# A change to a kernel

A Trainium2 kernel in raw Bass. Each change is traced through the code before it is run; then its result is given, and at the end why.

## The inputs

From the reference program:

~~~python
kernel_name = 'mk_flamingo_gated_d2_seqx_r8_ba0e2f'
~~~

The reference program's inputs, by name, type and shape:

~~~text
x: float32 [8, 56, 128]
ctx_1024: float32 [8, 1500, 128]
g_xattn: float32 [2]
g_ffn: float32 [2]
L0_ffn_w_q: float32 [128, 1024]
L0_ffn_keys: float32 [8, 32, 2, 64]
L0_ffn_w_down: float32 [8192, 128]
L0_ffn_w_up: float32 [8192, 128]
L1_xattn_Wq: float32 [128, 128]
L1_xattn_bq: float32 [128]
L1_xattn_Wk: float32 [128, 128]
L1_xattn_bk: float32 [128]
L1_xattn_Wv: float32 [128, 128]
L1_xattn_bv: float32 [128]
L1_xattn_Wo: float32 [128, 128]
L1_xattn_bo: float32 [128]
L1_ffn_W_router: float32 [128, 8]
L1_ffn_b_router: float32 [8]
L1_ffn_W1: float32 [8, 128, 512]
L1_ffn_b1: float32 [8, 512]
L1_ffn_W2: float32 [8, 512, 128]
L1_ffn_b2: float32 [8, 128]
~~~

## The kernel

This version passes the check below. Parts that the changes do not touch are left out, as marked.

~~~python
from contextlib import ExitStack
import concourse.bass as bass
from concourse import mybir
ALU = mybir.AluOpType
ACT = mybir.ActivationFunctionType
AX_X = mybir.AxisListType.X
F32 = mybir.dt.float32
BF16 = mybir.dt.bfloat16
F16 = mybir.dt.float16
I32 = mybir.dt.int32
U32 = mybir.dt.uint32
P = 128
BIG = 1.0e20
EPS = 1.0e-5
def view(ap, dims, offset=0):
    return bass.AP(tensor=ap.tensor, offset=ap.offset + offset, ap=[list(ap.ap[0])] + dims)
def build_gated_layers(nc, x_T, ctx_T, ctx_nat, g_xattn, g_ffn, weights, fold_w, w_tab, W1, W2, out):
    NB, NJ, D = out.shape
    NI = ctx_T.shape[1] // NB
    TOK = NB * NJ
    LB = P // NB
    C = 100
    NS = NI // C
    assert NS * C == NI and NS < LB and D == P
    BS = LB * (NJ + NS - 2)
    assert NI <= 2048
    STEPS = NJ + NS - 1
    PADJ = NS - 1
    JW = NJ + PADJ
    SLOT = C + 1
    OFF = float(NS * SLOT + 1)
    NEVER = 4096.0
    assert 2 * LB * SLOT - OFF <= 2048
    PIECE = 500
    NPIECE = NI // PIECE
    SPP = PIECE // C
    PAIRS = NB // 2
    UN = NPIECE * PAIRS
    J64 = P // 2
    SQ_RING, D_RING = 3, 3
    TB = 5
    NTB = STEPS // TB
    assert NTB * TB == STEPS
    KRING = 4
    STORES = 8
    VALUE_BANKS = (0, 1, 4, 5, 6, 7)
    EARLY_VALUES = 16
    DT_STEPS = PIECE // C
    NHK, NK = 8, 32
    FOLD = fold_w.shape[1] // 3 * 2
    NH = 16
    DH = D // NH
    HQ = NH * NJ
    NCH = -(-NI // P)
    VT, VTW = NH // 2, 2 * DH + 1
    VW = VT * VTW
    UNITS = NH // 2 * NPIECE
    PRODUCTS = ((0, 0), (1, 0), (2, 0), (0, 2), (0, 1), (1, 1))
    NPR = len(PRODUCTS) * 2 * DH
    KPIECE = 375
    KPB = NI // KPIECE
    NKP = NB * KPB
    KBANKS = (4, 5, 6, 7)
    KEYS_OF_CHUNK = [0, 1] + 7 * [3] + 5 * [2]
    KEY_STEPS = [range(sum(KEYS_OF_CHUNK[:k]), sum(KEYS_OF_CHUNK[:k + 1])) for k in range(NTB)]
    assert KPIECE * KPB == NI and KRING == len(KBANKS) and NKP == sum(KEYS_OF_CHUNK)
    MAXROW_AT = 10
    LEAD = 4
    DUE = [min(3 * (g + 1), 2 * (g + 1) + LEAD, (NB - 1) * UNITS) for g in range(NB * NCH)]
    assert all(DUE[b * NCH + MAXROW_AT - 1] >= (b + 1) * UNITS for b in range(NB - 1))
    NE, F = W1.shape[0], W1.shape[2]
    FC = F // P
    TT = TOK // 4
    CUT = 3 * TT
    LN_COLS = ((0, TOK),) + 3 * ((0, CUT), (CUT, TOK))
    LN_BANK = (0, 0, 7, 0, 3, 0, 3)
    PAIR_COLS = ((0, 2 * NJ), (2 * NJ, TOK))
    CODES = [(k * TB, TB) for k in range(NTB - 1)] + [(STEPS - TB, TB - 1), (STEPS - 1, 1)]
    NCODES = len(CODES)
    TILES = (range(3), range(3, 4))
    assert CUT % NJ == 0
    with ExitStack() as ctx:
        def sb(name, shape, dt=F32):
            return ctx.enter_context(nc.sbuf_tensor(name, shape, dt))
        def sem(name):
            return ctx.enter_context(nc.semaphore(name))
        banks = ctx.enter_context(nc.psum_tensor("banks", [P, 8, 512], F32))
        ps = [banks[:, i, :] for i in range(8)]
        ctxT = sb("ctxT", [P, NB * NI])
        N_DIST, N_NAT, N_JUMP, N_R = NB * BS + P, 4 * NS * D, NJ * C, (STEPS + 1) * SLOT
# ... lines 91 to 95 left out
        N_B = TB * C
        NVALS = NCH * NB * VW + 32
# ... lines 98 to 100 left out
        KQW = -(-3 * KPIECE // 2)
# ... lines 102 to 106 left out
        NW = NS * D
# ... lines 108 to 114 left out
        R = arena[:, o_R:]
        mring = work[:, 0:2 * N_B]
        dts = work[:, 2 * N_B:4 * N_B]
# ... lines 118 to 125 left out
        def later(rows, n, dt=F32):
            nonlocal taken
            words = n if dt == F32 else -(-n // 2)
            ap = work[0:rows, taken:taken + words]
            taken += words
            assert taken <= 10 * N_B + TB * SLOT
            return ap if dt == F32 else ap.bitcast(dt)
# ... lines 133 to 141 left out
        ident = sb("ident", [P, P])
        wts = sb("wts", [P, weights.shape[1]])
        at = 0
        def weight(n):
            nonlocal at
            at += n
            return wts[:, at - n:at]
# ... lines 149 to 153 left out
        key_parts = nc.dram_tensor("key_parts", (NB, 3, P, NI), BF16, kind="Internal").ap()
        G = 2 * DH
# ... lines 156 to 170 left out
        ZW = STEPS + 1
        zt = mring[:, 0:NB * ZW].rearrange("p (b j) -> p b j", b=NB)
        hit_at = mring[:, NB * ZW:NB * ZW + 2 * SLOT]
        EB = work[0:C, 6 * N_B:6 * N_B + NB * ZW // 2].bitcast(F16).rearrange("c (b j) -> c b j", b=NB)
        assert NB * ZW + 2 * SLOT <= 2 * N_B and NB * ZW <= 2 * N_B
        EDGES = NJ + 1
# ... lines 177 to 184 left out
        U = work[:, 8 * N_B:8 * N_B + NB // 2 * D].rearrange("p (t d) -> p t d", d=D)
# ... lines 186 to 202 left out
        SUM_BANK = (6, 7, 5, 4)
# ... lines 204 to 219 left out
        KPW = NH // 2 * NI // 2
        kp_words = [ctxT[:, 0:KPW], ctxT[:, KPW:2 * KPW], arena[:, o_kp:o_kp + KPW]]
        KP = [w.bitcast(BF16).rearrange("p (m i) -> p m i", m=NH // 2) for w in kp_words]
        assert o_kp + 4 * NHK * 2 * D <= o_R + N_R and KPW <= 4 * NHK * 2 * D
        QP = arena[:, o_att + 2 * HQ:o_att + 6 * HQ].bitcast(BF16).rearrange(
# ... lines 225 to 227 left out
        QS = later(P, 3 * 2 * TOK, BF16).rearrange("p (x n) -> p x n", x=3)
# ... lines 229 to 233 left out
        both = arena[:, o_att + 6 * HQ:o_att + 6 * HQ + 8 * NJ]
# ... lines 235 to 241 left out
        OAB = QS.rearrange("p x n -> p (x n)").bitcast(F32)[:, 0:2 * TOK].rearrange("p (a n) -> p a n", a=2)
# ... lines 243 to 284 left out
        s_dist = sem("distances_ready")
        s_dt = sem("distances_by_lane")
        s_dtc = sem("distances_by_lane_copied")
        s_scan = sem("column_scanned")
# ... lines 289 to 376 left out
        def piece(a, u):
            n, g = u // PAIRS, u % PAIRS
            return a.rearrange("p (b i) -> p b i", b=NB)[:, 2 * g:2 * g + 2, n * PIECE:(n + 1) * PIECE]
        def rises_of(k):
            o = N_B - C if k == NCODES - 1 else 0
            return rises[:, o:o + CODES[k][1] * C]
        def left_of(k):
            return left_last[:, :] if k == NCODES - 1 else left[k % 2][:, 0:CODES[k][1] * C]
# ... lines 385 to 392 left out
            def store_keys(n):
                sp.wait_ge(s_kx[2], n + 1)
                i = n % KPB * KPIECE
                sp.dma_start(key_parts[n // KPB, :, :, i:i + KPIECE].rearrange("x p i -> p x i"),
                             kq[n % STORES]).then_inc(s_kd[n % STORES], 16)
# ... lines 398 to 409 left out
            def load_key_parts(b):
                for c, (kx, _) in enumerate(PRODUCTS):
                    if b < 2 and c >= 2:
                        sp.wait_ge(s_kpl[b][c % 2], 16 * (c // 2))
                    sp.dma_start(KP[b % 3][c:NPR:len(PRODUCTS), :, :],
                                 key_parts[b, kx].rearrange("(m r) i -> r m i", r=2 * DH)
                                 ).then_inc(s_kpl[b % 3][c % 2], 16)
# ... lines 417 to 434 left out
        def _(pool):
            n = 0
            def done(ins):
                nonlocal n
                n += 1
                ins.then_inc(s_pool, 1)
            done(nc.gpsimd.memset(ident[:, :], 0.0))
            done(nc.gpsimd.iota(pidx[:, :], [[1, 1]], base=0, channel_multiplier=1))
            done(nc.gpsimd.memset(first[:, :], 0.0))
# ... lines 444 to 446 left out
            done(nc.gpsimd.iota(rowc2[:, :], [[2 * SLOT, NS]], base=2 - int(OFF), channel_multiplier=2,
                                allow_small_or_imprecise_dtypes=True))
            pool.wait_ge(s_pool, n)
            done(nc.gpsimd.affine_select(out=ident[:, :], in_=ident[:, :], compare_op=ALU.not_equal, fill=1.0,
                                         base=0, pattern=[[-1, P]], channel_multiplier=1))
            done(nc.gpsimd.affine_select(out=first[:, :], in_=first[:, :], compare_op=ALU.not_equal, fill=1.0,
                                         base=0, pattern=[[-LB, NB]], channel_multiplier=1))
            bv_ = blk[:, :].rearrange("p (b s) -> p b s", s=LB)
            done(nc.gpsimd.affine_select(out=bv_, in_=bv_, compare_op=ALU.is_ge, fill=0.0,
                                         base=0, pattern=[[-LB, NB], [0, LB]], channel_multiplier=1))
            pool.wait_ge(s_pool, n)
            nc.gpsimd.affine_select(out=bv_, in_=bv_, compare_op=ALU.is_ge, fill=0.0,
                                    base=LB - 1, pattern=[[LB, NB], [0, LB]], channel_multiplier=-1
                                    ).then_inc(s_const, 1)
            s_t = s_tabs
            done2 = lambda ins: ins.then_inc(s_t, 1)
            pool.wait_ge(s_lane32, 1)
            done2(nc.gpsimd.tensor_scalar(mk[:, 0:1], l32[:, :], float(DH), None, ALU.is_lt))
            done2(nc.gpsimd.tensor_scalar(mk2[:, :], l32[:, :], float(2 * DH), None, ALU.is_lt))
            pool.wait_ge(s_t, 2)
            done2(nc.gpsimd.tensor_tensor(mk[:, 1:2], mk2[:, :], mk[:, 0:1], ALU.subtract))
            done2(nc.gpsimd.tensor_scalar(mku[:, :], mk2[:, :], -1.0, 1.0, ALU.mult, ALU.add))
            pool.wait_ge(s_dt, NTB)
            for r in range(STORES):
                pool.wait_ge(s_kd[r], 16 * len(range(r, NKP, STORES)))
            vt = vals[:, 0:NCH * NB * VW].rearrange("p (c g w) -> p c g w", g=VT, w=VTW)
            nc.gpsimd.memset(vt[:, :, :, 2 * DH], 1.0).then_inc(s_vz, 1)
            nc.gpsimd.memset(vals[:, NCH * NB * VW:], 0.0).then_inc(s_vz, 1)
            nc.gpsimd.memset(vt[:, NCH - 1::NCH, 0, 0:32 - VTW], 0.0).then_inc(s_vz, 1)
            pool.wait_ge(s_hit, 1)
            nc.gpsimd.memset(U, 0.0).then_inc(s_laid, 1)
            nc.gpsimd.tensor_copy(rows16x, rowc2[:, :].unsqueeze(2).broadcast_to([C, NS, EDGES])).then_inc(s_laid, 1)
            pool.wait_ge(s_ebc, 2)
            done2(nc.gpsimd.iota(kiota, [[0, 2 * NHK], [1, NK]], base=-NK, channel_multiplier=0,
                                 allow_small_or_imprecise_dtypes=True))
            for t in range(4):
                pool.wait_ge(s_idx, t + 1)
                for h in range(NHK):
                    c = t * NHK + h
                    nc.gpsimd.indirect_dma_start(
                        out=gath[:, t, h, :], out_offset=None, in_=w_tab[:, :],
                        in_offset=bass.IndirectOffsetOnAxis(ap=idx[:, c:c + 1], axis=0)).then_inc(s_gath[t], 16)
            pool.wait_ge(s_t, 5)
            done2(nc.gpsimd.memset(QP[NPR:P, :, :, :], 0.0))
            pool.wait_ge(s_t, 6)
            done2(nc.gpsimd.memset(sel, 0.0))
            done2(nc.gpsimd.memset(identb, 0.0))
            pool.wait_ge(s_t, 8)
            selv = sel.rearrange("p (t m) -> p t m", m=32)
            done2(nc.gpsimd.affine_select(out=selv, in_=selv, compare_op=ALU.not_equal, fill=1.0, base=-2 * DH,
                                          pattern=[[-32, 4], [0, 32]], channel_multiplier=1))
            done2(nc.gpsimd.affine_select(out=identb, in_=identb, compare_op=ALU.not_equal, fill=1.0, base=0,
                                          pattern=[[-1, P]], channel_multiplier=1))
            pool.wait_ge(s_t, 10)
            pool.wait_ge(s_ex, NB // 2)
            nc.gpsimd.memset(ctxT[NPR:P, 0:2 * KPW], 1.0 + 0x3F80 / 2.0 ** 23).then_inc(s_one, 1)
            pool.wait_ge(s_otok, 4)
            pool.wait_ge(s_one, 1)
            nc.gpsimd.memset(kp_words[2][NPR:P, :], 1.0 + 0x3F80 / 2.0 ** 23).then_inc(s_one, 1)
            pool.wait_ge(s_one, 2)
            nc.gpsimd.iota(eiota[:, :, :], [[0, 4], [1, NE]], base=-NE, channel_multiplier=0,
                           allow_small_or_imprecise_dtypes=True).then_inc(s_et, 1)
            nc.gpsimd.memset(sele, 0.0).then_inc(s_et, 1)
            for part in range(3):
                pool.wait_ge(s_et, 2 + part)
                nc.gpsimd.affine_select(out=sele, in_=sele, compare_op=ALU.not_equal, fill=1.0, base=-part * NE,
                                        pattern=[[-1, NE], [0, P]], channel_multiplier=1).then_inc(s_et, 1)
            pool.wait_ge(s_t, 10)
            steps = 0
            def step(ins):
                nonlocal steps
                steps += 1
                ins.then_inc(s_nst, 1)
                pool.wait_ge(s_nst, steps)
            half = lambda i: nd[:, i, :]
            for b in range(NB - 1):
                pool.wait_ge(s_dnc, b + 1)
                step(nc.gpsimd.tensor_tensor(
                    masked[:, :].rearrange("p (x m q) -> p x m q", m=2, q=NJ),
# ... lines 526 to 530 left out
                nc.gpsimd.tensor_tensor(half(1), half(1), mku[:, 0:1].broadcast_to([P, 2 * NJ]), ALU.add
                                        ).then_inc(s_ndm, 1)
                pool.wait_ge(s_rcp, b + 1)
                step(nc.gpsimd.tensor_tensor(half(0), half(0), half(1), ALU.mult))
                nc.gpsimd.tensor_tensor(OAB[:, :, b * NJ:(b + 1) * NJ], half(0).rearrange("p (a q) -> p a q", a=2),
# ... lines 536 to 538 left out
        def _(act):
# ... lines 540 to 543 left out
            def squares(u):
                act.wait_ge(s_ctx[u], 16)
                if u >= SQ_RING:
                    act.wait_ge(s_dot, u - SQ_RING + 1)
                nc.scalar.activation(sqT[:, u % SQ_RING, :, :], piece(ctxT, u), ACT.Square).then_inc(s_sq, 1)
            def dist_of(u):
                n, g = u // PAIRS, u % PAIRS
                act.wait_ge(s_turn, u + 1)
                nc.scalar.activation(view(dist[:, :], [[JW, SPP], [BS, 2], [1, NJ]], 2 * g * BS + n * SPP * JW + PADJ),
                                     view(ps[2 + 4 * (u % 2)][0:C, :], [[P, SPP], [J64, 2], [1, NJ]]), ACT.Sqrt
                                     ).then_inc(s_dist, 1)
            squares(0)
            act.wait_ge(s_mw, 1)
            for i, (lo, hi) in enumerate(PAIR_COLS):
                act.wait_ge(s_var, i + 1)
                nc.scalar.activation(rstd[:, lo:hi], ps[i][:, lo:hi], ACT.Sqrt, bias=epsc[:, 0:1]).then_inc(s_std, 1)
            squares(1)
            squares(2)
            def lane_distances(q):
                act.wait_ge(s_dt, q + 1)
                if q >= 2:
                    act.wait_ge(s_scan, DT_STEPS * (q - 1))
                nc.scalar.activation(dts[:, (q % 2) * PIECE:(q % 2 + 1) * PIECE], ps[q % 2][:, 0:PIECE],
                                     ACT.Copy).then_inc(s_dtc, 1)
            def key_step(n):
                if n < NKP:
                    act.wait_ge(s_kp, n + 1)
                    if n >= STORES:
                        act.wait_ge(s_kd[n % STORES], 16 * (n // STORES))
                    nc.scalar.activation(kq[n % STORES][:, 0, :], ps[KBANKS[n % KRING]][:, 0:KPIECE], ACT.Identity,
                                         bias=cols[:, 1:2]).then_inc(s_kx[0], 1)
                for x in (1, 2):
                    m = n - x
                    if 0 <= m < NKP:
                        act.wait_ge(s_kr[x - 1], m + 1)
                        nc.scalar.activation(kq[m % STORES][:, x, :], ps[KBANKS[m % KRING]][:, 0:KPIECE], ACT.Identity,
                                             bias=cols[:, 1:2]).then_inc(s_kx[x], 1)
            def rise_signs(k):
                act.wait_ge(s_rise, k + 1)
                if k >= 1:
                    act.wait_ge(s_nv, min(k, NTB - 1))
                nc.scalar.activation(rises_of(k), rise[k % 2][:, 0:CODES[k][1] * C], ACT.Sign).then_inc(s_sgn, 1)
            for u in range(UN):
                if u % PAIRS == 1 and u > 1:
                    lane_distances(u // PAIRS - 1)
                dist_of(u)
                if u + SQ_RING < UN:
                    squares(u + SQ_RING)
            lane_distances(2)
            rise_signs(0)
            act.wait_ge(s_w, 16)
            key_step(0)
            lane_distances(3)
            for k in range(2, NTB):
                for i in KEY_STEPS[k]:
                    key_step(i)
                    if i == KEY_STEPS[k][0]:
                        rise_signs(k - 1)
                if k + 2 < NTB:
                    lane_distances(k + 2)
            rise_signs(NTB - 1)
            rise_signs(NTB)
            for n in range(NKP, NKP + 2):
                key_step(n)
# ... lines 608 to 611 left out
            for n in range(NCH // 4 * NB):
                b, i = n // (NCH // 4), n % (NCH // 4)
                act.wait_ge(s_vp, n + 1)
                tail = NI - (NCH - 1) * P if i == NCH // 4 - 1 else P
                for r, c0, c1 in ((P, 0, 4),) if tail == P else ((P, 0, 3), (tail, 3, 4)):
                    dst = vals[0:r, (b * NCH + 4 * i + c0) * VW:(b * NCH + 4 * i + c1) * VW].rearrange(
# ... lines 618 to 623 left out
            def path_sums(g):
                act.wait_ge(s_ex, g + 1)
                for par in range(2):
                    nc.scalar.activation(U[64 * par:64 * par + NJ, g, :], ps[SUM_BANK[g]][64 * par:64 * par + NJ, 0:D],
                                         ACT.Copy).then_inc(s_u, 1)
            for step in range(2):
                act.wait_ge(s_fold, step + 1)
                nc.scalar.activation(fold[:, :], ps[3], ACT.Copy).then_inc(s_fold_sb, 1)
            for g in range(NB // 2):
                path_sums(g)
            def deviation(k):
                lo, hi = LN_COLS[k]
                act.wait_ge(s_var, k)
                nc.scalar.activation(rstd[:, lo:hi], ps[LN_BANK[k]][:, lo:hi], ACT.Sqrt, bias=epsc[:, 0:1]
                                     ).then_inc(s_std, 1)
            for part, tiles in enumerate(TILES):
                act.wait_ge(s_xnk, part + 1)
                t0, t1 = tiles[0], tiles[-1] + 1
                nc.scalar.activation(x_tok[:, t0:t1, :], ps[4 + part][0:TT, t0 * D:t1 * D].rearrange(
                    "p (t d) -> p t d", d=D), ACT.Copy).then_inc(s_xnc, 1)
            act.wait_ge(s_sq2, 1)
            nc.scalar.activation(ssq[:, :], ssq[:, :], ACT.Sqrt, bias=epsc[0:TT, 0:1], scale=1.0 / D
                                 ).then_inc(s_dtok, 1)
            def gelu(t):
                if t == 0:
                    act.wait_ge(s_rtok, 1)
                act.wait_ge(s_hcol, t + 1)
                nc.scalar.activation(hcol[:, t, :], hcol[:, t, :], ACT.Gelu, scale=rtok[:, t:t + 1]
                                     ).then_inc(s_gelu, 1)
# ... lines 653 to 656 left out
            def maxima_rows(b):
                act.wait_ge(s_nmt, b + 1)
                nc.scalar.activation(QP[NPR:NPR + 3, :, b, :], maxrows[b % 2], ACT.Copy).then_inc(s_nmc, 1)
            def head_sums(b):
                act.wait_ge(s_pv, NCH * (b + 1))
                if b >= 1:
                    act.wait_ge(s_ob, b)
                nc.scalar.activation(Osb.rearrange("p a m q -> p (a m q)"), ps[6 + b % 2][:, 0:4 * NJ], ACT.Copy
                                     ).then_inc(s_oc, 1)
            def denominators(b):
                act.wait_ge(s_den, b + 1)
                nc.scalar.activation(both[:, 4 * NJ:8 * NJ], ps[6 + b % 2][:, 256:256 + 4 * NJ], ACT.Copy
                                     ).then_inc(s_dnc, 1)
            def query_rows(half, m, bank):
                act.wait_ge(s_ql, half * NH // 2 + m + 1)
                nc.scalar.activation(QP[0:NPR, m, half * NB // 2:(half + 1) * NB // 2, :],
                                     ps[bank][0:NPR, 0:TOK].rearrange("p (b n) -> p b n", n=2 * NJ), ACT.Copy
                                     ).then_inc(s_qpa, 1)
# ... lines 675 to 701 left out
            def hidden(i):
                act.wait_ge(s_h, i + 1)
                if i >= 4:
                    act.wait_ge(s_yu, i - 3)
                nc.scalar.activation(hT[:, i % 4, :], ps[5 + i % 2][:, 0:TOK], ACT.Relu, bias=b1s[:, i:i + 1]
                                     ).then_inc(s_hc, 1)
# ... lines 708 to 713 left out
            act.wait_ge(s_wtT, 1)
            nc.scalar.activation(wT, ps[2].bitcast(BF16)[0:3 * NE, 0:TOK], ACT.Copy).then_inc(s_wtc, 1)
            for e in range(NE):
                if e + 1 < NE:
                    hidden(FC * (e + 1))
                act.wait_ge(s_wb, e + 1)
                if e >= 2:
                    act.wait_ge(s_yc, e - 1)
                nc.scalar.activation(wBs[:, e % 2, :], ps[3 + e % 2][:, 0:TOK], ACT.Copy).then_inc(s_wbc, 1)
                if e + 1 < NE:
                    for i in range(1, FC):
# ... lines 725 to 729 left out
        def _(ve):
            n = 0
            def link(ins):
                nonlocal n
                n += 1
                ins.then_inc(s_dve, 1)
                ve.wait_ge(s_dve, n)
# ... lines 737 to 766 left out
            def centre(k):
                lo, hi = LN_COLS[k]
                ve.wait_ge(s_mean, k)
                link(nc.vector.tensor_tensor(xc[:, lo:hi], xT[:, lo:hi], ps[LN_BANK[k]][:, lo:hi], ALU.subtract))
                nc.vector.tensor_tensor(xsq[:, lo:hi], xc[:, lo:hi], xc[:, lo:hi], ALU.mult).then_inc(s_cen, 1)
            def scale(k):
                lo, hi = LN_COLS[k]
                ve.wait_ge(s_std, k)
                link(nc.vector.reciprocal(rstd[:, lo:hi], rstd[:, lo:hi]))
                nc.vector.tensor_tensor(xnT[:, lo:hi], xc[:, lo:hi], rstd[:, lo:hi], ALU.mult).then_inc(s_xn, 1)
# ... lines 777 to 796 left out
            ve.wait_ge(s_bb, 1)
            nc.vector.tensor_copy(bbc[:, :], ps[7][:, 0:PAIRS]).then_inc(s_bbe, 1)
            ve.wait_ge(s_bbe, 1)
            def d2_of(u):
                ve.wait_ge(s_dot, u + 1)
                if u >= D_RING:
                    ve.wait_ge(s_turn, u - D_RING + 1)
                g = u % PAIRS
                nc.vector.tensor_scalar(sd[:, u % D_RING, :], ps[4 + u % 2][:, 0:PIECE], bbc[:, g:g + 1], 0.0,
                                        ALU.add, ALU.max).then_inc(s_d2, 1)
# ... lines 807 to 809 left out
                def add_alignment(part):
                    t0, t1 = TILES[part][0], TILES[part][-1] + 1
                    ve.wait_ge(s_uT, part + 1)
                    x4 = xT[:, :].rearrange("p (t a j) -> p t a j", a=2, j=NJ)[:, t0:t1, :, :]
                    nc.vector.scalar_tensor_tensor(
                        out=x4, in0=ps[(3, 6)[part]][:, :].rearrange("p (t a j) -> p t a j", a=2, j=64)[
                            :, t0:t1, :, 0:NJ], scalar=gt[:, 0:1], in1=x4, op0=ALU.mult, op1=ALU.add
                        ).then_inc(s_xr, 1)
                    ve.wait_ge(s_xr, part + 1)
# ... lines 819 to 859 left out
                def down(t):
                    ve.wait_ge(s_gath[t], 16 * NHK)
                    link(nc.vector.tensor_tensor(pr, gath[:, t, :, 0:D], x_tok[:, t, :].unsqueeze(1).broadcast_to(
                        [TT, NHK, D]), ALU.mult))
                    nc.vector.tensor_reduce(hcol[:, t, :], pr, AX_X, ALU.add).then_inc(s_hcol, 1)
                    ve.wait_ge(s_hcol, t + 1)
                def up(t):
                    ve.wait_ge(s_gelu, t + 1)
                    link(nc.vector.tensor_tensor(hcol[:, t, :], hcol[:, t, :], score[:, t, :], ALU.mult))
                    link(nc.vector.tensor_tensor(pr, gath[:, t, :, D:], hcol[:, t, :].unsqueeze(2).broadcast_to(
                        [TT, NHK, D]), ALU.mult))
                    nc.vector.tensor_reduce(x_tok[:, t, :], view(prod[0:TT, :], [[1, D], [D, NHK]]), AX_X, ALU.add
                                            ).then_inc(s_otok, 1)
                    ve.wait_ge(s_otok, t + 1)
                def add_memory(part):
                    lo, hi = LN_COLS[3 + part]
                    ve.wait_ge(s_oT, part + 1)
                    nc.vector.scalar_tensor_tensor(out=xT[:, lo:hi], in0=ps[(1, 6)[part]][:, lo:hi], scalar=gt[:, 2:3],
                                                   in1=xT[:, lo:hi], op0=ALU.mult, op1=ALU.add).then_inc(s_xr, 1)
                    ve.wait_ge(s_xr, 3 + part)
# ... lines 880 to 909 left out
                def reduce_scores(b, u):
                    k = b * UNITS + u
                    ve.wait_ge(s_s1, k + 1)
                    nc.vector.tensor_reduce(mx3[:, b % 2, u // NPIECE, u % NPIECE:u % NPIECE + 1],
                                            ps[k % 2][0:2 * NJ, 0:PIECE], AX_X, ALU.max
                                            ).then_inc(s_mx, 1)
                def reduce_pair(m):
                    ve.wait_ge(s_s1, NPIECE * (m + 1))
                    b0 = NPIECE * (m % 2)
                    nc.vector.tensor_reduce(mx3[:, 0, m, :], banks[0:2 * NJ, b0:b0 + NPIECE, 0:PIECE], AX_X,
                                            ALU.max).then_inc(s_mx, NPIECE)
# ... lines 921 to 937 left out
                def invert(b):
                    ve.wait_ge(s_ndm, b + 1)
                    nc.vector.reciprocal(nd[:, 1, :], nd[:, 1, :]).then_inc(s_rcp, 1)
# ... lines 941 to 962 left out
                def chained(ins):
                    nonlocal n
                    n += 1
                    ins.then_inc(s_dve, 1)
# ... lines 967 to 980 left out
                def add_attention(part):
                    lo, hi = LN_COLS[5 + part]
                    ve.wait_ge(s_wo, part + 1)
                    link(nc.vector.tensor_scalar(xc[:, lo:hi], ps[1][:, lo:hi], cols[:, 2:3], None, ALU.add))
                    nc.vector.scalar_tensor_tensor(out=xT[:, lo:hi], in0=xc[:, lo:hi], scalar=gt[:, 1:2],
                                                   in1=xT[:, lo:hi], op0=ALU.mult, op1=ALU.add).then_inc(s_xr, 1)
                    ve.wait_ge(s_xr, 5 + part)
# ... lines 988 to 999 left out
            def expert_layer():
# ... lines 1001 to 1030 left out
                for e in range(NE):
                    ve.wait_ge(s_yu, FC * (e + 1))
                    ve.wait_ge(s_wbc, e + 1)
                    dst = xsq if e == 0 else xc
                    ins = nc.vector.scalar_tensor_tensor(
                        out=dst[:, :], in0=ps[7 if e % 2 else 0][:, 0:TOK], scalar=b2s[:, e:e + 1],
                        in1=wBs[:, e % 2, :], op0=ALU.add, op1=ALU.mult)
                    ins.then_inc(s_yc, 1)
# ... lines 1039 to 1043 left out
            shift = [LB - 1] + list(range(LB - 1)) + [2 * LB - 1] + list(range(LB, 2 * LB - 1))
            three = lambda a: a.rearrange("p (t c) -> p t c", c=C)
            def jump_inputs(k):
                t, n = CODES[k]
                nc.vector.tensor_tensor(three(left_of(k)), R_slot(t, n, 1, C), R_slot(t, n, 0, C), ALU.is_lt)
                nc.vector.tensor_tensor(three(rise[k % 2][:, 0:n * C]), R_slot(t + 1, n, 0, C),
                                        three(mring[:, t % (2 * TB) * C:(t % (2 * TB) + n) * C]), ALU.subtract
                                        ).then_inc(s_rise, 1)
            def rows_not_left(k):
                n = CODES[k][1]
                ve.wait_ge(s_sgn, k + 1)
                nc.vector.tensor_tensor(never[k % 2][:, 0:n * C], rises_of(k), left_of(k), ALU.is_lt
                                        ).then_inc(s_nv, 1)
            def jump_targets(k):
                t, n = CODES[k]
                ve.wait_ge(s_code, k + 1)
                nc.vector.tensor_tensor_scan(where[:, t * SLOT:(t + n) * SLOT], gate[:, 0:n * SLOT],
                                             ps[3 - k % 2][:, 0:n * SLOT], 0.0, ALU.add, ALU.max).then_inc(s_carry, 1)
            D2_AT = {1: (6,), 3: (7,), 5: (8, 9), 7: (10,), 8: (11,)}
            for t in range(STEPS):
                for u in D2_AT.get(t, ()):
                    d2_of(u)
                m = mring[:, (t % (2 * TB)) * C:(t % (2 * TB) + 1) * C]
                if t >= 1:
                    ve.wait_ge(s_scan, t)
                nc.vector.tensor_tensor(m, R_slot(t, 1, 1, C), R_slot(t, 1, 0, C), ALU.min)
                link(nc.vector.stream_shuffle(R_slot(t + 1, 1, 0, 1), R_slot(t, 1, C, 1), shift))
                if t % DT_STEPS == 0:
                    ve.wait_ge(s_dtc, t // DT_STEPS + 1)
                d = dts[:, (t % (2 * DT_STEPS)) * C:(t % (2 * DT_STEPS) + 1) * C]
                nc.vector.tensor_tensor_scan(view(R, [[1, C]], (t + 1) * SLOT + 1), m, d,
                                             R[:, (t + 1) * SLOT:(t + 1) * SLOT + 1], ALU.min, ALU.add
                                             ).then_inc(s_scan, 1)
                if t % TB == 0 and t >= 2 * TB:
                    rows_not_left(t // TB - 2)
                if t % TB == 1 and t >= TB:
                    jump_inputs(t // TB - 1)
                if t == STEPS - 2:
                    rows_not_left(NTB - 2)
                    ve.wait_ge(s_scan, t + 1)
                    ve.wait_ge(s_code, NTB - 2)
                    jump_inputs(NTB - 1)
                if t % TB == 4 and t >= 2 * TB:
                    jump_targets(t // TB - 2)
            ve.wait_ge(s_scan, STEPS)
            rows_not_left(NTB - 1)
            jump_inputs(NTB)
            jump_targets(NTB - 2)
            rows_not_left(NTB)
            jump_targets(NTB - 1)
            jump_targets(NTB)
            nc.vector.tensor_scalar(zt[:, :, 0:1], first[:, :].unsqueeze(2), -OFF, None, ALU.mult)
            ve.wait_ge(s_carry, NCODES)
            for t in range(STEPS - 1, 0, -1):
                if t < STEPS - 1:
                    ve.wait_ge(s_hop, STEPS - 1 - t)
                e = e_last[:, 0:1] if t == STEPS - 1 else ps[2][:, t:t + 1]
                nc.vector.scalar_tensor_tensor(
                    out=hit_at.rearrange("p (c k) -> p c k", k=2),
# ... lines 1103 to 1111 left out
            def edges_less_rows(g):
                ve.wait_ge(s_ebc, g // 2 + 1)
                nc.vector.tensor_tensor(
                    above[g % 2][:, :, 0:EDGES * NS].rearrange("c b (s x) -> c b s x", s=NS),
                    bass.AP(tensor=EB.tensor, offset=EB.offset + 2 * g * ZW,
                            ap=[EB.ap[0], [ZW, 2], [1, NS], [1, EDGES]]),
                    rows16x.unsqueeze(1).broadcast_to([C, 2, NS, EDGES]), ALU.subtract
                    ).then_inc(s_above, 1)
            def edges_not_above(g):
                ve.wait_ge(s_above, g + 1)
                if g:
                    ve.wait_ge(s_pm, 2 * g)
                nc.vector.tensor_scalar(begun, above[g % 2][:, :, 0:EDGES * NS], 0.0, None, ALU.is_le
                                        ).then_inc(s_begun, 1)
            def path_masks(g):
                ve.wait_ge(s_begun, g + 1)
                if g >= 2:
                    ve.wait_ge(s_ex, g - 1)
                for par in range(2):
                    nc.vector.scalar_tensor_tensor(
                        out=Pm[:, g % 2, :, par * NJ:(par + 1) * NJ],
                        in0=above[g % 2][:, par, 0:EDGES * NS].rearrange("c (s x) -> c s x", s=NS)[:, :, 1:EDGES],
                        scalar=0.0, in1=begun[:, par, :].rearrange("c (s x) -> c s x", s=NS)[:, :, 0:NJ],
                        op0=ALU.is_ge, op1=ALU.mult
                        ).then_inc(s_pm, 1)
# ... lines 1137 to 1153 left out
        def _(pe):
            def mean_of(k):
                lo, hi = LN_COLS[k]
                nc.tensor.matmul(ps[LN_BANK[k]][:, lo:hi], meanw[:, :], xT[:, lo:hi], start=True, stop=True
                                 ).then_inc(s_mean, 1)
            def variance_of(k):
                lo, hi = LN_COLS[k]
                pe.wait_ge(s_cen, k + 1)
                nc.tensor.matmul(ps[LN_BANK[k]][:, lo:hi], meanw[:, :], xsq[:, lo:hi], start=True, stop=True
                                 ).then_inc(s_var, 1)
            def dots(u):
                n, g = u // PAIRS, u % PAIRS
                pe.wait_ge(s_ctx[u], 16)
                if u < 2:
                    pe.wait_ge(s_xm, u + 1)
                else:
                    pe.wait_ge(s_d2, u - 1)
                for h in range(2):
                    nc.tensor.matmul(ps[4 + u % 2][h * J64:(h + 1) * J64, 0:PIECE], xm2[:, 2 * g + h, :],
                                     piece(ctxT, u)[:, h, :], start=True, stop=False, skip_group_check=True)
                pe.wait_ge(s_sq, u + 1)
                for h in range(2):
                    last = nc.tensor.matmul(ps[4 + u % 2][h * J64:(h + 1) * J64, 0:PIECE], ones[:, 0:J64],
                                            sqT[:, u % SQ_RING, h, :], start=False, stop=True,
                                            skip_group_check=True)
                last.then_inc(s_dot, 1)
            def turn(u):
                pe.wait_ge(s_d2, u + 1)
                if u >= 2:
                    pe.wait_ge(s_dist, u - 1)
                for s in range(SPP):
                    last = nc.tensor.transpose(view(ps[2 + 4 * (u % 2)][0:C, :], [[1, P]], s * P),
                                               sd[:, u % D_RING, s * C:(s + 1) * C], ident[:, :])
                last.then_inc(s_turn, 1)
            def keep_busy(bank, n, cols=TB * C):
                for _ in range(n):
                    nc.tensor.matmul(bank[:, 0:cols], one16[:, :], steps16[:, 0:cols], start=True, stop=True,
                                     skip_group_check=True)
            pe.wait_ge(s_mw, 1)
            pe.wait_ge(s_x, 16)
            for i, (lo, hi) in enumerate(PAIR_COLS):
                nc.tensor.matmul(ps[i][:, lo:hi], meanw[:, :], xT[:, lo:hi], start=True, stop=True).then_inc(s_mean, 1)
            for i, (lo, hi) in enumerate(PAIR_COLS):
                pe.wait_ge(s_cen, i + 1)
                nc.tensor.matmul(ps[i][:, lo:hi], meanw[:, :], xsq[:, lo:hi], start=True, stop=True).then_inc(s_var, 1)
            dots(0)
            pe.wait_ge(s_cen, 3)
            for g in range(PAIRS):
                last = nc.tensor.matmul(ps[7][:, g:g + 1], xn2[:, 2 * g:2 * g + 2, :].rearrange("p b j -> p (b j)"),
                                        ones[:, 0:1], start=True, stop=True)
            last.then_inc(s_bb, 1)
            pe.wait_ge(s_pool, 9)
            pe.wait_ge(s_const, 3)
            def lane_columns(q):
                if q >= 2:
                    pe.wait_ge(s_dtc, q - 1)
                for i in range(DT_STEPS):
                    t = q * DT_STEPS + i
                    src = view(dist[:, :], [[JW - 1, P]], t + PADJ)
                    last = nc.tensor.transpose(ps[q % 2][:, i * C:(i + 1) * C], src, ident[0:C, 0:C])
                last.then_inc(s_dt, 1)
            def keys_of(n):
                if n >= KRING:
                    pe.wait_ge(s_kx[2], n - KRING + 1)
                nc.tensor.matmul(ps[KBANKS[n % KRING]][:, 0:KPIECE], Wk_sb[:, :],
                                 ctxT[:, n * KPIECE:(n + 1) * KPIECE], start=True, stop=False,
                                 skip_group_check=True).then_inc(s_kp, 1)
            def take_off(n, x):
                pe.wait_ge(s_kx[x], n + 1)
                nc.tensor.matmul(ps[KBANKS[n % KRING]][:, 0:KPIECE], minusb[:, :], kq[n % STORES][:, x, :],
                                 start=False, stop=(x == 1), skip_group_check=True).then_inc(s_kr[x], 1)
            def key_step(n):
                if n + 1 < NKP:
                    keys_of(n + 1)
                if n < NKP:
                    take_off(n, 0)
                if n >= 1:
                    take_off(n - 1, 1)
            def jump_codes(k):
                pe.wait_ge(s_nv, k + 1)
                if k >= 2:
                    pe.wait_ge(s_carry, k - 1)
                bank, n = ps[3 - k % 2], CODES[k][1]
                inner = view(bank, [[SLOT, n], [1, C]], 1)
                nc.tensor.matmul(bank[:, 0:n * SLOT], one16[:, :], steps16[:, 0:n * SLOT], start=True, stop=False,
                                 skip_group_check=True)
                nc.tensor.matmul(inner, one16[:, :], left_of(k), start=False, stop=False,
                                 skip_group_check=True)
                nc.tensor.matmul(inner, never16[:, :], never[k % 2][:, 0:n * C], start=False, stop=True,
                                 skip_group_check=True).then_inc(s_code, 1)
            def value(i):
                n, k = i // 4, i % 4
                b, c = i // NCH, i % NCH
                if k == 0 and n >= 6:
                    pe.wait_ge(s_vc, n - 5)
                rows = min(P, NI - c * P)
                last = nc.tensor.matmul(ps[VALUE_BANKS[n % 6]][0:rows, k * D:(k + 1) * D],
                                        ctxT[:, b * NI + c * P:b * NI + c * P + rows], Wv_sb, start=True, stop=True)
                if k == 3:
                    last.then_inc(s_vp, 1)
            for u in range(1, UN):
                dots(u)
                turn(u - 1)
                if u % PAIRS == 1 and u > 1:
                    pe.wait_ge(s_dist, u - 1)
                    lane_columns(u // PAIRS - 1)
            turn(UN - 1)
            pe.wait_ge(s_w, 16)
            pe.wait_ge(s_blk, 1)
            pe.wait_ge(s_dist, UN)
            lane_columns(2)
            keys_of(0)
            key_step(0)
            lane_columns(3)
            for k in range(2, NTB):
                for i in KEY_STEPS[k]:
                    key_step(i)
                    if i == KEY_STEPS[k][0]:
                        jump_codes(k - 2)
                if k + 2 < NTB:
                    lane_columns(k + 2)
                if k >= NTB - 2:
                    pe.wait_ge(s_dtc, k + 1)
                    for i in range(4 * (k + 2 - NTB), 4 * (k + 3 - NTB)):
                        value(i)
            jump_codes(NTB - 2)
            pe.wait_ge(s_kx[2], NKP - 3)
            for i in range(8, 12):
                value(i)
            jump_codes(NTB - 1)
            pe.wait_ge(s_kx[2], NKP - 2)
            for i in range(12, 14):
                value(i)
            jump_codes(NTB)
            key_step(NKP)
            for i in range(14, EARLY_VALUES):
# ... lines 1290 to 1336 left out
            def sums_transposed(part):
                pe.wait_ge(s_u, 2 * (TILES[part][-1] + 1))
                for t in TILES[part]:
                    last = nc.tensor.transpose(ps[(3, 6)[part]][:, t * P:(t + 1) * P], U[:, t, :], ident[:, :])
                last.then_inc(s_uT, 1)
            def similarities(t):
                nc.tensor.matmul(ps[t][0:TT, :], xT[:, t * TT:(t + 1) * TT], fold[:, :],
                                 start=True, stop=True).then_inc(s_sim, 1)
            def tokens(part):
                for t in TILES[part]:
                    last = nc.tensor.matmul(ps[4 + part][0:TT, t * D:(t + 1) * D], xT[:, t * TT:(t + 1) * TT],
                                            cmat[:, :], start=True, stop=True)
                last.then_inc(s_xnk, 1)
# ... lines 1350 to 1367 left out
            for part, tiles in enumerate(TILES):
# ... lines 1369 to 1380 left out
                nc.tensor.matmul(ps[2][:, lo:hi], Wq_sb, xc[:, lo:hi], start=True, stop=True).then_inc(s_q, 1)
            def query_rows(half, m, bank):
                n0 = half * TOK
                for x in range(3):
                    last = nc.tensor.matmul(ps[bank][0:NPR, 0:TOK], picks[:, m, x, :], QS[:, x, n0:n0 + TOK],
                                            start=(x == 0), stop=(x == 2))
                last.then_inc(s_ql, 1)
# ... lines 1388 to 1396 left out
            def project_output(part):
                lo, hi = LN_COLS[5 + part]
                pe.wait_ge(s_ob, hi // NJ)
                for half in range(2):
                    last = nc.tensor.matmul(ps[1][:, lo:hi], WoAB[:, half, :], OAB[:, half, lo:hi],
                                            start=(half == 0), stop=(half == 1))
                last.then_inc(s_wo, 1)
# ... lines 1404 to 1417 left out
            def maxima_to_rows(b):
                pe.wait_ge(s_np, b + 1)
                if b >= 2:
                    pe.wait_ge(s_ob, b - 1)
                for pair in range(NH // 2):
                    last = nc.tensor.transpose(maxrows[b % 2][:, pair, :], npart[:, pair, :],
                                               identb[0:2 * NJ, 0:2 * NJ])
                last.then_inc(s_nmt, 1)
# ... lines 1426 to 1506 left out
            def hidden(i):
                e, c = i // FC, i % FC
                if i >= 2:
                    pe.wait_ge(s_hc, i - 1)
                nc.tensor.matmul(ps[5 + i % 2][:, 0:TOK], W1s[:, e, c * P:(c + 1) * P], xnT[:, :],
                                 start=True, stop=True).then_inc(s_h, 1)
            def output(i):
                e, c = i // FC, i % FC
                pe.wait_ge(s_hc, i + 1)
                if c == 0 and e >= 2:
                    pe.wait_ge(s_yc, e - 1)
                nc.tensor.matmul(ps[7 if e % 2 else 0][:, 0:TOK], W2s[:, i, :], hT[:, i % 4, :],
                                     start=(c == 0), stop=(c == FC - 1)).then_inc(s_yu, 1)
# ... lines 1520 to 1546 left out
_INS = ["x_T", "ctx_T", "ctx_nat", "g_xattn", "g_ffn", "weights", "fold_w", "w_tab", "L1_ffn_W1", "L1_ffn_W2"]
def laid_weights(inputs, np):
    v = lambda name: np.asarray(inputs["L1_" + name], np.float32)
    WoAB, bvAB = np.zeros((P, 2, P), np.float32), np.zeros((P, 2), np.float32)
    Wo, bv = v("xattn_Wo").reshape(2, 4, 16, P), v("xattn_bv").reshape(2, 4, 16)
    for half in range(2):
        for q in range(4):
            WoAB[32 * q:32 * q + 16, half], bvAB[32 * q:32 * q + 16, half] = Wo[half, q], bv[half, q]
    NE = v("ffn_b2").shape[0]
    return np.concatenate([
        v("xattn_Wk"), np.stack([v("xattn_bq"), v("xattn_bk"), v("xattn_bo")], axis=1), v("xattn_Wq"), v("xattn_Wv"),
        WoAB.reshape(P, -1), bvAB, v("ffn_W_router"), v("ffn_b1").reshape(NE, -1, P).transpose(2, 0, 1).reshape(P, -1),
        v("ffn_b2").T, np.tile(v("ffn_b_router"), (P, 1))], axis=1)
def laid_fold(inputs, np):
    keys = np.asarray(inputs["L0_ffn_keys"], np.float32)
    kt = np.zeros((2, 64, 2, 4, 2, 32), np.float32)
    for a in range(2):
        kt[a, :, :, :, a, :] = keys.reshape(4, 2, 32, 2, 64)[:, a].transpose(3, 2, 0, 1)
    wq = np.asarray(inputs["L0_ffn_w_q"]).reshape(P, -1, P).transpose(2, 1, 0)
    return np.concatenate([wq.reshape(P, -1), kt.reshape(P, -1)], axis=1)
def kernel(**inputs):
# ... lines 1568 to 1580 left out
    for name in _INS:
        a = np.ascontiguousarray(laid[name])
        arrays[f"in_{name}"] = a
        args.append(nc.dram_tensor(f"in_{name}", a.shape, mybir.dt.from_np(a.dtype), kind="ExternalInput").ap())
    shape = np.asarray(inputs["x"]).shape
    args.append(nc.dram_tensor("out_x", shape, mybir.dt.float32, kind="ExternalOutput").ap())
# ... lines 1587 to 1590 left out
~~~

## The check

Each version is built for the chip and then run in the instruction-level simulator with its race detector on. The run must end, and the outputs must be finite and agree with the reference within bounds. A version can fail by a data race, a semaphore race, a deadlock, NaN or inf, wrong values, a read of memory that it has not written, or a refusal by the build. The simulator fills memory that was never written with NaN and refuses most reads of bytes that still belong to an earlier tile.

## Change 1, to the kernel above

~~~diff
--- before.py
+++ after.py
@@ -61,6 +61,8 @@
     KPB = NI // KPIECE
     NKP = NB * KPB
     KBANKS = (4, 5, 6, 7)
+    SPLIT = 3
+    lanes_done = lambda q: q + min(q, SPLIT)
     KEYS_OF_CHUNK = [0, 1] + 7 * [3] + 5 * [2]
     KEY_STEPS = [range(sum(KEYS_OF_CHUNK[:k]), sum(KEYS_OF_CHUNK[:k + 1])) for k in range(NTB)]
     assert KPIECE * KPB == NI and KRING == len(KBANKS) and NKP == sum(KEYS_OF_CHUNK)
@@ -466,7 +468,7 @@
             pool.wait_ge(s_t, 2)
             done2(nc.gpsimd.tensor_tensor(mk[:, 1:2], mk2[:, :], mk[:, 0:1], ALU.subtract))
             done2(nc.gpsimd.tensor_scalar(mku[:, :], mk2[:, :], -1.0, 1.0, ALU.mult, ALU.add))
-            pool.wait_ge(s_dt, NTB)
+            pool.wait_ge(s_dt, lanes_done(NTB))
             for r in range(STORES):
                 pool.wait_ge(s_kd[r], 16 * len(range(r, NKP, STORES)))
             vt = vals[:, 0:NCH * NB * VW].rearrange("p (c g w) -> p c g w", g=VT, w=VTW)
@@ -560,11 +562,13 @@
             squares(1)
             squares(2)
             def lane_distances(q):
-                act.wait_ge(s_dt, q + 1)
-                if q >= 2:
-                    act.wait_ge(s_scan, DT_STEPS * (q - 1))
-                nc.scalar.activation(dts[:, (q % 2) * PIECE:(q % 2 + 1) * PIECE], ps[q % 2][:, 0:PIECE],
-                                     ACT.Copy).then_inc(s_dtc, 1)
+                parts = ((0, C), (C, PIECE)) if q < SPLIT else ((0, PIECE),)
+                for i, (lo, hi) in enumerate(parts):
+                    act.wait_ge(s_dt, lanes_done(q) + 1 + i)
+                    if q >= 2 and i == 0:
+                        act.wait_ge(s_scan, DT_STEPS * (q - 1))
+                    nc.scalar.activation(dts[:, (q % 2) * PIECE + lo:(q % 2) * PIECE + hi], ps[q % 2][:, lo:hi],
+                                         ACT.Copy).then_inc(s_dtc, 1)
             def key_step(n):
                 if n < NKP:
                     act.wait_ge(s_kp, n + 1)
@@ -584,7 +588,7 @@
                     act.wait_ge(s_nv, min(k, NTB - 1))
                 nc.scalar.activation(rises_of(k), rise[k % 2][:, 0:CODES[k][1] * C], ACT.Sign).then_inc(s_sgn, 1)
             for u in range(UN):
-                if u % PAIRS == 1 and u > 1:
+                if u % PAIRS == 0 and u > 1:
                     lane_distances(u // PAIRS - 1)
                 dist_of(u)
                 if u + SQ_RING < UN:
@@ -1059,7 +1063,7 @@
                 ve.wait_ge(s_code, k + 1)
                 nc.vector.tensor_tensor_scan(where[:, t * SLOT:(t + n) * SLOT], gate[:, 0:n * SLOT],
                                              ps[3 - k % 2][:, 0:n * SLOT], 0.0, ALU.add, ALU.max).then_inc(s_carry, 1)
-            D2_AT = {1: (6,), 3: (7,), 5: (8, 9), 7: (10,), 8: (11,)}
+            D2_AT = {1: (6,), 3: (7,), 5: (8,), 6: (9,), 7: (10,), 9: (11,)}
             for t in range(STEPS):
                 for u in D2_AT.get(t, ()):
                     d2_of(u)
@@ -1069,7 +1073,9 @@
                 nc.vector.tensor_tensor(m, R_slot(t, 1, 1, C), R_slot(t, 1, 0, C), ALU.min)
                 link(nc.vector.stream_shuffle(R_slot(t + 1, 1, 0, 1), R_slot(t, 1, C, 1), shift))
                 if t % DT_STEPS == 0:
-                    ve.wait_ge(s_dtc, t // DT_STEPS + 1)
+                    ve.wait_ge(s_dtc, lanes_done(t // DT_STEPS) + 1)
+                if t % DT_STEPS == 1 and t < SPLIT * DT_STEPS:
+                    ve.wait_ge(s_dtc, lanes_done(t // DT_STEPS + 1))
                 d = dts[:, (t % (2 * DT_STEPS)) * C:(t % (2 * DT_STEPS) + 1) * C]
                 nc.vector.tensor_tensor_scan(view(R, [[1, C]], (t + 1) * SLOT + 1), m, d,
                                              R[:, (t + 1) * SLOT:(t + 1) * SLOT + 1], ALU.min, ALU.add
@@ -1161,7 +1167,7 @@
                 pe.wait_ge(s_cen, k + 1)
                 nc.tensor.matmul(ps[LN_BANK[k]][:, lo:hi], meanw[:, :], xsq[:, lo:hi], start=True, stop=True
                                  ).then_inc(s_var, 1)
-            def dots(u):
+            def dots(u, between=lambda: None):
                 n, g = u // PAIRS, u % PAIRS
                 pe.wait_ge(s_ctx[u], 16)
                 if u < 2:
@@ -1171,6 +1177,7 @@
                 for h in range(2):
                     nc.tensor.matmul(ps[4 + u % 2][h * J64:(h + 1) * J64, 0:PIECE], xm2[:, 2 * g + h, :],
                                      piece(ctxT, u)[:, h, :], start=True, stop=False, skip_group_check=True)
+                between()
                 pe.wait_ge(s_sq, u + 1)
                 for h in range(2):
                     last = nc.tensor.matmul(ps[4 + u % 2][h * J64:(h + 1) * J64, 0:PIECE], ones[:, 0:J64],
@@ -1206,11 +1213,13 @@
             pe.wait_ge(s_const, 3)
             def lane_columns(q):
                 if q >= 2:
-                    pe.wait_ge(s_dtc, q - 1)
+                    pe.wait_ge(s_dtc, lanes_done(q - 1))
                 for i in range(DT_STEPS):
                     t = q * DT_STEPS + i
                     src = view(dist[:, :], [[JW - 1, P]], t + PADJ)
                     last = nc.tensor.transpose(ps[q % 2][:, i * C:(i + 1) * C], src, ident[0:C, 0:C])
+                    if i == 0 and q < SPLIT:
+                        last.then_inc(s_dt, 1)
                 last.then_inc(s_dt, 1)
             def keys_of(n):
                 if n >= KRING:
@@ -1251,12 +1260,15 @@
                                         ctxT[:, b * NI + c * P:b * NI + c * P + rows], Wv_sb, start=True, stop=True)
                 if k == 3:
                     last.then_inc(s_vp, 1)
+            def lanes_of_piece(n):
+                pe.wait_ge(s_dist, PAIRS * (n + 1))
+                lane_columns(n)
             for u in range(1, UN):
-                dots(u)
+                if u % PAIRS == 1 and u > 1:
+                    dots(u, lambda: lanes_of_piece(u // PAIRS - 1))
+                else:
+                    dots(u)
                 turn(u - 1)
-                if u % PAIRS == 1 and u > 1:
-                    pe.wait_ge(s_dist, u - 1)
-                    lane_columns(u // PAIRS - 1)
             turn(UN - 1)
             pe.wait_ge(s_w, 16)
             pe.wait_ge(s_blk, 1)
@@ -1273,7 +1285,7 @@
                 if k + 2 < NTB:
                     lane_columns(k + 2)
                 if k >= NTB - 2:
-                    pe.wait_ge(s_dtc, k + 1)
+                    pe.wait_ge(s_dtc, lanes_done(k + 1))
                     for i in range(4 * (k + 2 - NTB), 4 * (k + 3 - NTB)):
                         value(i)
             jump_codes(NTB - 2)
~~~

### Trace

1. The diff, hunk by hunk.
   - Constants: adds `SPLIT = 3` and `lanes_done(q) = q + min(q, SPLIT)`.
   - Pool: the `s_dt` wait becomes `lanes_done(NTB)`.
   - ACT `lane_distances`: for q < 3, two copies, columns 0:100 and 100:500, from `ps[q % 2]` into `dts`, with waits on `s_dt` and increments of `s_dtc`.
   - ACT loop: `lane_distances` moves from u % 4 == 1 to u % 4 == 0.
   - DVE `D2_AT`: units 9 and 11 move one step later.
   - DVE: `s_dtc` waits are renumbered, and one is added at t % 5 == 1.
   - PE `dots`: a callback between its two matmul pairs (banks 4/5).
   - PE `lane_columns`: an extra `s_dt` increment on the first transpose when q < 3, and a renumbered `s_dtc` wait.
   - PE loop: `lane_columns(0)` and `(1)` now run inside `dots(5)` and `dots(9)`.
   - PE value section: `s_dtc` wait renumbered.

2. Sizes. `KEYS_OF_CHUNK` has 14 entries summing to 32, so NTB = 14, NKP = 32 and STEPS = 70. PAIRS = 4 comes with NB = 8, so NI = 4 * 375 = 1500. Hence NS = 15, NJ = 56, JW = 70, NPIECE = 3, UN = 12, LB = 16 and BS = 1104. `lanes_done` gives 0, 2, 4, 6, 7, ..., 17 for q = 0, 1, 2, 3, 4, ..., 14.

3. Semaphore totals. PE adds two to `s_dt` for each of q = 0, 1, 2 and one for each of the eleven others: 6 + 11 = 17, which equals `lanes_done(14)`. ACT's waits are 1 and 2 for q = 0, 3 and 4 for q = 1, 5 and 6 for q = 2, 7 for q = 3, and 17 for q = 13. `s_dtc` has the same numbering. Does the double increment fall on one instruction? At i = 0 `last` is transpose 0, while the trailing `last.then_inc` acts on transpose 4. They are distinct, and PE completes matmuls in program order.

4. DVE waits on the copies. At t = 0 it waits for 1, at t = 1 for 2, at t = 5 for 3, at t = 6 for 4, at t = 10 for 5, at t = 11 for 6, and at t = 15 for 7. At t = 65 it waits for `lanes_done(13) + 1` = 17. Step 0 reads `dts` columns 0:100, exactly the first part; step 1 onward reads the second part after its increment. No read of `dts` gets ahead of its write.

5. WAR on `dts` and on banks 0 and 1. For q = 2 the wait `s_scan >= 5` precedes part 0, and part 1 follows on the same strict FIFO engine, so slot 0 has been consumed by steps 0..4. PE's `lane_columns(2)` waits `s_dtc >= lanes_done(1)` = 2, both copies of q = 0. `lane_columns(3)` waits for 4, both copies of q = 1. Reuse between different q is ordered.

6. Do the moved transposes read `dist` too early? `lanes_of_piece(0)` waits `s_dist >= 4`, so units 0..3 are written. Lane s at step t reads s*69 + t + 14, which is row s, j = t - s. With t <= 4 the needed rows are 0..4, piece 0. `lanes_of_piece(1)` waits for 8 and needs rows 0..9. Lane 15 at t = 0 reads offset 1049, row 14, j = 55, which units 8..11 write later. Those writes wait for `s_turn >= 9`, from `turn(8)`, which PE issues after `lane_columns(0)`. That order holds. The initial fill of padding is in left-out lines and its need is unchanged.

7. Does the callback damage the open accumulation? `dots(5)` has written bank 5 with `start=True`; the callback writes bank 0. `dots(9)` also uses bank 5; its callback writes bank 1. As the Trainium skill's page "PSUM — Partial Sum Buffer" states, a start clears bits only in its own bank and quadrants. Bank 5's partial sums survive.

8. Could the new order cause a cycle? Inside `dots(5)` PE waits for `dist_of(3)`, which needs `turn(3)`, issued after `dots(4)`. ACT reaches `lane_distances(0)` before `dist_of(4)`, having issued `squares(6)`, so `s_sq >= 6` for the rest of `dots(5)` is available. `dots(9)` first waits `s_d2 >= 8`, from `d2_of(7)` at t = 3, then `s_dist >= 8`. `turn(7)` was issued after `dots(8)`, and `squares(9)` at ACT u = 6. DVE at t = 5 runs `d2_of(8)`, then waits for `s_dtc` 3, served by `lane_columns(1)` without `d2_of(9)`. At t = 6 `d2_of(9)` needs `dots(9)` complete, possible after the callback. At t = 9 `d2_of(11)` needs `dots(11)`, whose `s_d2 >= 10` came at t = 6, and `s_turn >= 9`. At t = 10 the first part of q = 2 can follow. The printed chain ends without a cycle.

9. What may touch `ps[q % 2]` between the two `s_dt` increments? PE for q = 0 executes:
   - transpose i = 0 into `ps[0][:, 0:100]`, `s_dt` = 1;
   - transposes i = 1..4 into `ps[0][:, 100:500]`, `s_dt` = 2 only on the last.

   ACT, at `s_dt >= 1`, executes `nc.scalar.activation(dts[:, lo:hi], ps[q % 2][:, lo:hi], ACT.Copy)` with (0, 100). The columns read are complete. However, both ranges lie in bank 0 (500 fp32 = 2000 bytes of its 2048) and both use all 128 partitions.

10. Does any line order that read against transposes 1..4? PE has no wait inside the `for i in range(DT_STEPS)` loop; the `s_dtc` wait stands before it and only for q >= 2. ACT's wait is 1, not 2, for part 0. The transposes read `dist` and `ident`, already ready, so PE goes straight on while ACT starts. The same pattern recurs at q = 1 (bank 1, `s_dt` 3) and q = 2 (bank 0, `s_dt` 5). The PSUM page named in step 7 says a TensorE write and a ScalarE read on one bank and quadrant at once are a collision, even at disjoint columns, and that guarding must be by bank × quadrant. The old code waited for all five transposes before ACT touched the bank.

11. Do the second parts and the remaining hunks behave? Part 1 waits for the last transpose, so it is ordered. In the value section `lanes_done(k + 1)` is 16 for k = 12 and 17 for k = 13, both copies through q = 12 and q = 13, matching the old 13 and 14. The pool wait of 17 covers every transpose.

12. Weighing. Counts, `dts` reads, `dist` reads and progress all close. The unordered pair is ACT's read of bank 0 columns 0:100 against PE's writes of bank 0 columns 100:500, first inside `dots(5)` and repeated for q = 1 and q = 2. Values would be right by bytes, so the expected failure is a PSUM bank conflict reported as a race. The remaining doubt is whether the detector counts disjoint columns of one bank in this window.

Verdict before the run: it fails with a data race (chance of passing: 14 in 100).

### Result

The version failed with a data race.

~~~text
PsumBankConflict: PSUM bank conflict (core 0): Activation READ(banks) and the earlier PE WRITE(banks) both use PSUM bank 0, partitions 0-31, and nothing orders them: the earlier instruction is PE instruction #55 and engine Activation is only synchronized with PE instructions through #51.
Prior Instruction I-3051 :  PE Matmult out=[dt.float32@banks_set+400:[[4096, 128], [1, 100]]] in=[dt.float32@ident_set:[[128, 100], [1, 100]], dt.float32@arena_set+18:[[29411, 100], [69, 128]]] start_tensor_calc=True stop_tensor_calc=True is_transpose=True tile_size=(128, 128) tile_position=(0, 0)  update:S[distances_by_lane]++1
Current Instruction I-505 : ACT Activation wait:S[distances_by_lane]>=1 out=[dt.float32@work_set+1000:[[5505, 128], [1, 100]]] in=[dt.float32@banks_set:[[4096, 128], [1, 100]], 0, 1, 0] func=ActivationFunctionType.Copy  update:S[distances_by_lane_copied]++1
~~~

## Trying a fix

Steps 9 and 10 found it: ACT I-505, released at `distances_by_lane` 1 (PE #51, transpose 0), reads bank 0 while PE #55, transpose 4 at column 400, writes it. `lane_columns` must wait for ACT's first copy before transpose 1, for all three split q.

~~~diff
--- before.py
+++ after.py
@@ -1221,4 +1221,5 @@
                     if i == 0 and q < SPLIT:
                         last.then_inc(s_dt, 1)
+                        pe.wait_ge(s_dtc, lanes_done(q) + 1)
                 last.then_inc(s_dt, 1)
             def keys_of(n):
~~~

PE now waits for `s_dtc` 1, 3 and 5 before transposes 1 to 4, so each bank has one user at a time. The new risk is a cycle. ACT reaches each first copy after `dist_of(3)`, `dist_of(7)` or `dist_of(11)`, whose turns precede the callback or call, and `s_scan` 5 needs only copies of q = 0 and earlier units. Counts stay the same. What remains is a fault in left-out lines or one hidden by the first. Chance of passing: 88 in 100.

The patched version passed the check.

The run confirms that the patch cures the fault at q = 0, 1 and 2, and that the wait inside `dots(5)` and `dots(9)` closes no cycle; the patched version was not run on a chip. It keeps the early first part, the callback and `D2_AT`. It gives up the overlap of transposes 1 to 4 with ACT's first copy.

## Why change 1 failed

The deciding rule is on the Trainium skill's page "PSUM — Partial Sum Buffer": two engines on one bank and quadrant must be ordered, even at disjoint columns. Before the change, a single `s_dt` increment after all five transposes kept ACT off the bank. A chip would be harmed whenever the accesses overlap: the page gives `PSUM_COLLISION`, status 1004 and mostly wrong data for the reader (not run here).

The trace in hindsight. The forecast before the first run was right, by the right cause. Steps 9 and 10 decided it. Step 12's "Values would be right by bytes" is false for a chip whenever the accesses overlap: the PSUM page says colliding readers mostly get wrong data. The counts recomputed hold: `lanes_done(14)` = 17, NB = 8 and NI = 1500, `s_d2` 8 before `dots(9)`, and lane 15 at offset 1049. The first result settles the doubt in step 12: the checker does count disjoint columns of one bank. The pass of the patched version, which keeps the moved callback and the new `D2_AT`, supports the closings of steps 6 to 8. Step 6 left the padding fill to left-out lines. Step 11's "both copies" does not fit q = 12 and q = 13, which are copied once each; 16 and 17 count all copies through them, so its conclusion holds.

To carry over. When a PSUM evacuation is split so that the reader starts after the first of several writes, check that the remaining writes wait for that read or go to another bank or quadrant, since disjoint columns do not separate two engines; then recheck the reuse waits of every bank used, and that an added wait closes no cycle.
